# Two spectral mixing layers as one raw Bass kernel: DFT products, per-mode block MLP, inverse DFT with float32r hi/lo split, hand-placed semaphores

A Trainium2 kernel in raw Bass, reviewed for correctness before it was run.

## The reference

~~~python
import numpy as np
import jax
import jax.numpy as jnp
def _softmax(x, axis=-1):
    return jax.nn.softmax(x, axis=axis)
def _gelu(x):
    return jax.nn.gelu(x, approximate=True)
def _silu(x):
    return jax.nn.silu(x)
def _sigmoid(x):
    return jax.nn.sigmoid(x)
def _layernorm(x, axis=-1, eps=1e-05):
    m = jnp.mean(x, axis=axis, keepdims=True)
    v = jnp.var(x, axis=axis, keepdims=True)
    return (x - m) / jnp.sqrt(v + eps)
def _scatter_add(tgt, idx, src, axis=0):
    return tgt.at[idx].add(src)
def _segment_sum(src, seg, n):
    return jax.ops.segment_sum(src, seg, n)
kernel_name = 'mk_conv_seq_d2_conv_nhwc768_r2_0c302d'
def setup_inputs(seed: int=0):
    np.random.seed(seed)
    _w = jnp.asarray
    def _rec_inputs():
        import jax
        import jax.numpy as jnp
        _gk = jax.random.key(seed)
        x = -2.692e-05 + 0.9999 * jax.random.normal(jax.random.fold_in(_gk, 1), (4, 45, 90, 384), jnp.float32)
        return x
    x = _rec_inputs()
    def _L0_conv_setup():
        import jax, jax.numpy as jnp
        import numpy as np
        NUM_BLOCKS = 8
        BLOCK = 48
        FACTOR = 1
        LAM = 0.01
        FRAC = 1.0
        SCALE = 0.02
        def _softshrink(v, lam):
            return jnp.where(v > lam, v - lam, jnp.where(v < -lam, v + lam, 0.0))
        key = jax.random.key(seed)
        k1, k2, k3, k4, k5 = jax.random.split(key, 5)
        B, H, W, C = (4, 45, 90, 384)
        x = jax.random.normal(k1, (B, H, W, C), jnp.float32)
        w1 = SCALE * jax.random.normal(k2, (2, NUM_BLOCKS, BLOCK, BLOCK * FACTOR), jnp.float32)
        b1 = SCALE * jax.random.normal(k3, (2, NUM_BLOCKS, BLOCK * FACTOR), jnp.float32)
        w2 = SCALE * jax.random.normal(k4, (2, NUM_BLOCKS, BLOCK * FACTOR, BLOCK), jnp.float32)
        b2 = SCALE * jax.random.normal(k5, (2, NUM_BLOCKS, BLOCK), jnp.float32)
        return {'x': x, 'w1': w1, 'b1': b1, 'w2': w2, 'b2': b2}
    _L0_conv_all = _L0_conv_setup()
    _L0_conv_in = {k: v for k, v in _L0_conv_all.items() if k in ('w1', 'b1', 'w2', 'b2')}
    del _L0_conv_all
    def _L1_conv_setup():
        import jax, jax.numpy as jnp
        import numpy as np
        NUM_BLOCKS = 8
        SPARSITY = 0.01
        HARD_FRAC = 1.0
        HSF = 1
        SCALE = 0.02
        def _softshrink(v, lam):
            return jnp.sign(v) * jnp.maximum(jnp.abs(v) - lam, 0.0)
        key = jax.random.key(seed)
        ks = jax.random.split(key, 5)
        B, H, W, C = (4, 45, 90, 384)
        nb, bs = (NUM_BLOCKS, C // NUM_BLOCKS)
        x = jax.random.normal(ks[0], (B, H, W, C), jnp.float32)
        w1 = SCALE * jax.random.normal(ks[1], (2, nb, bs, bs * HSF), jnp.float32)
        b1 = SCALE * jax.random.normal(ks[2], (2, nb, bs * HSF), jnp.float32)
        w2 = SCALE * jax.random.normal(ks[3], (2, nb, bs * HSF, bs), jnp.float32)
        b2 = SCALE * jax.random.normal(ks[4], (2, nb, bs), jnp.float32)
        return {'x': x, 'w1': w1, 'b1': b1, 'w2': w2, 'b2': b2}
    _L1_conv_all = _L1_conv_setup()
    _L1_conv_in = {k: v for k, v in _L1_conv_all.items() if k in ('w1', 'b1', 'w2', 'b2')}
    del _L1_conv_all
    return {'x': x, 'L0_conv_w1': _L0_conv_in['w1'], 'L0_conv_b1': _L0_conv_in['b1'], 'L0_conv_w2': _L0_conv_in['w2'], 'L0_conv_b2': _L0_conv_in['b2'], 'L1_conv_w1': _L1_conv_in['w1'], 'L1_conv_b1': _L1_conv_in['b1'], 'L1_conv_w2': _L1_conv_in['w2'], 'L1_conv_b2': _L1_conv_in['b2']}
def reference(x, L0_conv_w1, L0_conv_b1, L0_conv_w2, L0_conv_b2, L1_conv_w1, L1_conv_b1, L1_conv_w2, L1_conv_b2):
    import jax
    import jax.numpy as jnp
    def _L0_conv_ref(x, w1, b1, w2, b2):
        import jax, jax.numpy as jnp
        import numpy as np
        NUM_BLOCKS = 8
        BLOCK = 48
        FACTOR = 1
        LAM = 0.01
        FRAC = 1.0
        SCALE = 0.02
        def _softshrink(v, lam):
            return jnp.where(v > lam, v - lam, jnp.where(v < -lam, v + lam, 0.0))
        B, H, W, C = x.shape
        xf = x.astype(jnp.float32)
        f = jnp.fft.fft2(xf, axes=(1, 2), norm='ortho')
        Xh = f.real - f.imag
        Wf = W // 2 + 1
        Xh = Xh[:, :, :Wf, :].reshape(B, H, Wf, NUM_BLOCKS, BLOCK)
        total = H // 2 + 1
        kept = int(total * FRAC)
        lo, hi = (total - kept, min(total + kept, H))
        Xk = Xh[:, lo:hi, :kept]
        o1 = jax.nn.relu(jnp.einsum('bhwni,nio->bhwno', Xk, w1[0]) + b1[0])
        o2 = jnp.einsum('bhwni,nio->bhwno', o1, w2[0]) + b2[0]
        spec = jnp.zeros((B, H, Wf, NUM_BLOCKS, BLOCK), jnp.float32)
        spec = spec.at[:, lo:hi, :kept].set(_softshrink(o2, LAM))
        spec = spec.reshape(B, H, Wf, C).astype(jnp.complex64)
        y = jnp.fft.ifft2(spec, s=(H, W), axes=(1, 2), norm='ortho').real
        return y.astype(x.dtype) + x
    def _L1_conv_ref(x, w1, b1, w2, b2):
        import jax, jax.numpy as jnp
        import numpy as np
        NUM_BLOCKS = 8
        SPARSITY = 0.01
        HARD_FRAC = 1.0
        HSF = 1
        SCALE = 0.02
        def _softshrink(v, lam):
            return jnp.sign(v) * jnp.maximum(jnp.abs(v) - lam, 0.0)
        bias = x
        B, H, W, C = x.shape
        nb, bs = (NUM_BLOCKS, C // NUM_BLOCKS)
        Wh = W // 2 + 1
        xf = jnp.fft.rfft2(x.astype(jnp.float32), axes=(1, 2), norm='ortho')
        xf = xf.reshape(B, H, Wh, nb, bs)
        total_modes = H // 2 + 1
        kept_modes = int(total_modes * HARD_FRAC)
        r0 = total_modes - kept_modes
        r1 = min(total_modes + kept_modes, H)
        c1 = min(kept_modes, Wh)
        xs = xf[:, r0:r1, :c1]
        xr, xi = (jnp.real(xs), jnp.imag(xs))
        mm = lambda a, w: jnp.einsum('bhwni,nio->bhwno', a, w)
        o1r = jax.nn.relu(mm(xr, w1[0]) - mm(xi, w1[1]) + b1[0])
        o1i = jax.nn.relu(mm(xi, w1[0]) + mm(xr, w1[1]) + b1[1])
        o2r = _softshrink(mm(o1r, w2[0]) - mm(o1i, w2[1]) + b2[0], SPARSITY)
        o2i = _softshrink(mm(o1i, w2[0]) + mm(o1r, w2[1]) + b2[1], SPARSITY)
        z = jnp.zeros((B, H, Wh, nb, bs), jnp.complex64)
        z = z.at[:, r0:r1, :c1].set((o2r + 1j * o2i).astype(jnp.complex64))
        y = jnp.fft.irfft2(z.reshape(B, H, Wh, C), s=(H, W), axes=(1, 2), norm='ortho')
        return y.astype(x.dtype) + bias
    def _gn(v, G=32, eps=1e-05):
        B_, H_, W_, C_ = v.shape
        g = v.reshape(B_, H_, W_, G, C_ // G)
        m = jnp.mean(g, axis=(1, 2, 4), keepdims=True)
        s = jnp.var(g, axis=(1, 2, 4), keepdims=True)
        return ((g - m) / jnp.sqrt(s + eps)).reshape(v.shape)
    def _ln_c(v, eps=1e-06):
        m = jnp.mean(v, axis=-1, keepdims=True)
        s = jnp.var(v, axis=-1, keepdims=True)
        return (v - m) / jnp.sqrt(s + eps)
    def _ln_t(v, eps=1e-05):
        m = jnp.mean(v, axis=-1, keepdims=True)
        s = jnp.var(v, axis=-1, keepdims=True)
        return (v - m) / jnp.sqrt(s + eps)
    def _to_tokens(v):
        B_, H_, W_, C_ = v.shape
        return v.reshape(B_, H_ * W_, C_)
    def _from_tokens(t, like):
        return t.reshape(like.shape)
    x = _L0_conv_ref(x, L0_conv_w1, L0_conv_b1, L0_conv_w2, L0_conv_b2)
    x = _L1_conv_ref(x, L1_conv_w1, L1_conv_b1, L1_conv_w2, L1_conv_b2)
    return x
_drawn_inputs = setup_inputs
def setup_inputs(seed=0):
    import zlib
    import numpy as np
    out = dict(_drawn_inputs(seed))
    spreads = {}
    factors = {'L0_conv_w1': 8.0,
     'L0_conv_b1': 8.0,
     'L0_conv_w2': 8.0,
     'L0_conv_b2': 8.0,
     'L1_conv_w1': 4.64,
     'L1_conv_b1': 8.0,
     'L1_conv_w2': 3.845,
     'L1_conv_b2': 3.753}
    for name, (base, spread) in spreads.items():
        noise = np.random.default_rng([zlib.crc32(name.encode()), seed]).standard_normal(out[name].shape)
        drawn = base * np.exp(spread * noise) if base else spread * noise
        out[name] = jnp.asarray(drawn.astype(out[name].dtype))
    for name, factor in factors.items():
        out[name] = (out[name] * factor).astype(out[name].dtype)
    return out
~~~

## The kernel

A first version; none has passed the check yet.

The kernel runs both spectral layers on four images, two resident in SBUF at a time, with every Fourier transform written as a product against constant cosine and sine matrices. For each layer it transforms along W and spills to DRAM. A skewed six-step loop then does the H transform, the two block-diagonal layers, softshrink and the inverse H transform. The inverse W transform is added to the resident image in place. Softshrink comes from a bias raised by LAM, a relu, and one min-then-subtract whose negative sign is folded into the inverse matrices. The inverse W product runs in float32r, with data and matrices split into high and low parts to keep fp32 accuracy.

~~~python
from contextlib import ExitStack
import numpy as np
import concourse.bass as bass
from concourse import mybir
F32 = mybir.dt.float32
F32R = mybir.dt.float32r
ALU = mybir.AluOpType
ACT = mybir.ActivationFunctionType
B, H, W, C = 4, 45, 90, 384
KW = (H // 2 + 1)
KWP = KW + 1
BS = 48
NBLK = C // BS
LAM = 0.01
HH = H // 2 + 1
T2 = 64
PR = T2 + H
SUBS = 2
ITERS = B // SUBS
STEPK = 4
STEPS = KWP // STEPK
NM = STEPK * H
HP = (H + 1) // 2
FCH = 3
NFC = -(-HP // FCH)
XCH = 9
NXC = H // XCH
NCONST = {}
def constants():
    w, kw = np.arange(W), np.arange(KWP)
    h, kh = np.arange(H), np.arange(H)
    norm = 1 / np.sqrt(H * W)
    live = (kw < KW)
    parts = {}
    def put(name, rows):
        full = np.zeros((128, rows.shape[1]))
        full[: rows.shape[0]] = rows
        parts[name] = full
    aw = 2 * np.pi * np.outer(w, kw) / W
    put("w_fwd", np.concatenate([np.cos(aw) * live, np.sin(aw) * live], 1))
    ah = 2 * np.pi * np.outer(h, kh) / H
    co, si = np.cos(ah) * norm, np.sin(ah) * norm
    pair = lambda a, b: np.stack([a, b], 1).reshape(2 * H, H)
    put("h_cas", pair(co + si, co - si))
    put("h_re", pair(co, -si))
    put("h_im", pair(-si, -co))
    ci, sn = -np.cos(ah.T) * norm, -np.sin(ah.T) * norm
    real = np.concatenate([ci[:, :HH], sn[:, :HH]], 1)
    up = np.zeros((PR, 2 * HH))
    up[T2:] = real
    put("u0_lo", real)
    put("u0_hi", up)
    both = np.zeros((PR, 2 * H))
    both[:H] = np.concatenate([ci, sn], 1)
    both[T2:] = np.concatenate([-sn, ci], 1)
    put("u1", both)
    for name, weight, sign in (("w_pos", live * 1.0, -1), ("w_neg", live * 1.0, 1), ("w_one", live * np.where(kw == 0, 1.0, 2.0), -1)):
        rows = np.stack([np.cos(aw.T) * weight[:, None], sign * np.sin(aw.T) * weight[:, None]], 1).reshape(2 * KWP, W)
        put(name, np.concatenate([rows, rows], 0))
    put("ident", np.eye(128))
    sign = np.ones((128, 1))
    sign[BS:2 * BS] = -1
    put("sign", sign)
    at, where = 0, {}
    for name, a in parts.items():
        where[name] = (at, a.shape[1])
        at += a.shape[1]
    return np.concatenate(list(parts.values()), 1).astype(np.float32), where
def spectral_layers(nc, x, l0_w1, l0_b1, l0_w2, l0_b2, l1_w1, l1_b1, l1_w2, l1_b2, const, out, where):
    ctx = ExitStack()
    with ctx:
        sb = lambda name, shape, dt=F32: ctx.enter_context(nc.sbuf_tensor(name, shape, dt))
        sem = lambda name: ctx.enter_context(nc.semaphore(name))
        scr_f = [nc.dram_tensor(f"scr_f{s}", (H, 2 * KWP, C), F32, kind="Internal").ap() for s in range(SUBS)]
        scr_i = [[nc.dram_tensor(f"scr_i{l}{s}", (2, 2 * KWP, (HH, H)[l], C), F32, kind="Internal").ap()
                  for s in range(SUBS)] for l in range(2)]
        img = [sb(f"img{s}", [128, H, C]) for s in range(SUBS)]
        cst = sb("cst", [128, const.shape[1]])
        K = {n: cst[:, a:a + m] for n, (a, m) in where.items()}
        iw_hi = {n: sb(f"{n}_hi", [128, W], F32R) for n in ("w_pos", "w_neg", "w_one")}
        iw_lo = {n: sb(f"{n}_lo", [128, W], F32R) for n in ("w_pos", "w_neg", "w_one")}
        w1 = [sb("w1_0", [2 * BS + 1, NBLK // 2, 2 * BS]), sb("w1_1", [2 * BS + 1, NBLK, 2 * BS])]
        w2 = [sb("w2_0", [2 * BS + 1, NBLK // 2, 2 * BS]), sb("w2_1", [2 * BS + 1, NBLK, 2 * BS])]
        jring = sb("jring", [128, 6, C], F32R)
        grow = sb("grow", [128, STEPK, C])
        z = sb("z", [128, 2, 2 * C])
        xt = sb("xt", [2 * BS + 1, NBLK, NM])
        o1 = sb("o1", [2 * BS + 1, NBLK, NM])
        ss = sb("ss", [112, 4, STEPK * 2, T2])
        late = sb("late", [128, 4 * 2 * NM + STEPK * C])
        fring = late[:, 0:2 * FCH * C].rearrange("p (k j c) -> p k j c", k=2, j=FCH)
        clip = late[:, 0:4 * 2 * NM].rearrange("p (q n) -> p q n", q=4)
        spec = late[:, 4 * 2 * NM:].rearrange("p (k c) -> p k c", k=STEPK)
        et = sb("et", [128, 2, 2, C], F32R)
        ps = ctx.enter_context(nc.psum_tensor("ps", [128, 8, 512], F32))
        c_ld, w_ld, w_ok = sem("const_loaded"), sem("weights_loaded"), sem("weights_ready")
        img_clr = [sem(f"img{s}_cleared") for s in range(SUBS)]
        ps_clr, wfix = sem("psum_cleared"), sem("weights_cleared")
        x_ld = [[sem(f"x{s}_{k}_loaded") for k in range(NXC)] for s in range(SUBS)]
        y_st = [[sem(f"y{s}_{k}_stored") for k in range(NXC)] for s in range(SUBS)]
        fw_mm, fw_act, fw_dve = sem("fw_product"), sem("fw_copied_act"), sem("fw_copied_dve")
        f_st = [sem(f"f_slot{k}_stored") for k in range(2)]
        mid = []
        for l in range(2):
            m = {n: sem(f"l{l}_{n}") for n in ("a_mm", "b_mm", "c_mm", "d_mm", "t_mm", "e_mm", "a_act", "a_dve",
                                               "b_act", "b_dve", "c_act", "c_dve", "d_clip", "d_ss", "t_act", "t_dve",
                                               "e_hi", "e_lo", "g_ld")}
            m["e_st"] = [sem(f"l{l}_e_slot{k}_stored") for k in range(2)]
            mid.append(m)
        j_ld = [[sem(f"j{l}_slot{k}_loaded") for k in range((2, 3)[l])] for l in range(2)]
        iw_mm, iw_add = sem("iw_product"), sem("iw_added")
        JS, JH, JC = (2, 3), (3, 2), (-(-HH // 3), -(-H // 2))
        uses = lambda l, k: len(range(k, JC[l], JS[l]))
        jobs_of = lambda l, c: (min(3 * c + 3, HP) if l == 0 else c + 1)
        def phases():
            for l in range(2):
                for kind in ("fwd", "mid", "inv"):
                    for s in range(SUBS):
                        yield kind, l, s
        def fw_count(it, l, s):
            return (it * 2 + l) * SUBS + s
        def mid_count(it, s, i):
            return (it * SUBS + s) * STEPS + i
        def skewed(eng, first, rest, both):
            first(0)
            with eng.Fori(1, STEPS) as i:
                both(i)
            rest(STEPS - 1)
        def inv_rows(l, j):
            if l == 0:
                return [j, H - j] if j else [0]
            return [2 * j, 2 * j + 1][: H - 2 * j]
        def dve_copy(dst, src):
            return nc.vector.tensor_copy(dst, src)
        def dve_relu(dst, src):
            return nc.vector.tensor_scalar(dst, src, 0.0, None, ALU.max)
        def dve_mid(dve, l, s, it):
            m, nb = mid[l], (2, 4)[l]
            def d_ss(n):
                for q in range(nb):
                    dve.wait_ge(m["d_clip"], n * nb + q + 1)
                    rows = (2 * BS, T2 + BS)[l]
                    for r in range(2):
                        part = slice(r * NM, (r + 1) * NM)
                        dst = ss[0:rows, 2 * q + r, 0:STEPK, 0:H] if l == 0 else ss[0:rows, q, r:2 * STEPK:2, 0:H]
                        last = nc.vector.scalar_tensor_tensor(
                            out=dst, in0=clip[0:rows, q, part].rearrange("p (k m) -> p k m", m=H), scalar=2 * LAM,
                            in1=ps[0:rows, 4 + q, part].rearrange("p (k m) -> p k m", m=H), op0=ALU.min, op1=ALU.subtract)
                    last.then_inc(m["d_ss"], 1)
            def e_lo(n):
                for q in range(nb):
                    dve.wait_ge(m["e_hi"], n * nb + q + 1)
                    rows = (T2 + 2 * HH, 2 * H)[l]
                    nc.vector.tensor_tensor(et[0:rows, q % 2, 1, :], ps[0:rows, 4 + q, 0:C],
                                            et[0:rows, q % 2, 0, :].bitcast(F32), ALU.subtract).then_inc(m["e_lo"], 1)
            def first(i):
                n = mid_count(it, s, i)
                for q in range(1, nb, 2):
                    a_copy(dve, dve_copy, l, n, q, "a_dve")
                for q in range(1, nb, 2):
                    b_copy(dve, dve_copy, l, n, q, "b_dve")
                for q in range(1, nb, 2):
                    c_relu(dve, dve_relu, l, n, q, "c_dve")
            def rest(i):
                n = mid_count(it, s, i)
                d_ss(n)
                for q in range(1, nb, 2):
                    t_copy(dve, dve_copy, l, n, q, "t_dve")
                e_lo(n)
            def both(i):
                n, o = mid_count(it, s, i), mid_count(it, s, i - 1)
                for q in range(1, nb, 2):
                    a_copy(dve, dve_copy, l, n, q, "a_dve")
                d_ss(o)
                for q in range(1, nb, 2):
                    b_copy(dve, dve_copy, l, n, q, "b_dve")
                for q in range(1, nb, 2):
                    t_copy(dve, dve_copy, l, o, q, "t_dve")
                for q in range(1, nb, 2):
                    c_relu(dve, dve_relu, l, n, q, "c_dve")
                e_lo(o)
            skewed(dve, first, rest, both)
        def copy_fwd(eng, j, ph):
            c = j // FCH
            rows = T2 + 2 * KWP if 2 * j + 1 < H else 2 * KWP
            if c >= 2:
                eng.wait_ge(f_st[c % 2], 32 * (ph * (NFC // 2) + c // 2))
            else:
                eng.wait_ge(f_st[c % 2], 32 * (ph * (NFC // 2)))
            eng.wait_ge(fw_mm, ph * HP + j + 1)
            dst, src = fring[0:rows, c % 2, j % FCH, :], ps[0:rows, j % 8, 0:C]
            if j % 2 == 0:
                nc.scalar.activation(dst, src, ACT.Copy).then_inc(fw_act, 1)
            else:
                nc.vector.tensor_copy(dst, src).then_inc(fw_dve, 1)
        def a_copy(eng, copy, l, n, q, done):
            nb = (2, 4)[l]
            eng.wait_ge(mid[l]["a_mm"], n * nb + q + 1)
            if l == 0:
                dst, src = z[0:PR, q, 0:C], ps[0:PR, q, 0:C]
            else:
                dst = z[0:PR, q // 2, :].rearrange("p (b r c) -> p b r c", r=2, c=BS)[:, :, q % 2, :]
                src = ps[0:PR, q, 0:C].rearrange("p (b c) -> p b c", c=BS)
            copy(dst, src).then_inc(mid[l][done], 1)
        def b_copy(eng, copy, l, n, q, done):
            nb = (2, 4)[l]
            eng.wait_ge(mid[l]["b_mm"], n * nb + q + 1)
            pair, b0, bank = (q, 0, 2 + q) if l == 0 else (q // 2, 4 * (q % 2), q)
            dst = xt[0:2 * BS, b0:b0 + 4, pair * 2 * H:(pair + 1) * 2 * H].rearrange("p b (k m) -> p b k m", k=2)
            src = ps[0:2 * BS, bank, :].rearrange("p (b k m) -> p b k m", b=4, k=2)[:, :, :, 0:H]
            copy(dst, src).then_inc(mid[l][done], 1)
        def c_relu(eng, relu, l, n, q, done):
            nb = (2, 4)[l]
            eng.wait_ge(mid[l]["c_mm"], n * nb + q + 1)
            dst = o1[0:2 * BS, 2 * q:2 * q + 2, :].rearrange("p b n -> p (b n)")
            relu(dst, ps[0:2 * BS, q, 0:2 * NM]).then_inc(mid[l][done], 1)
        def t_copy(eng, copy, l, n, q, done):
            nb = (2, 4)[l]
            eng.wait_ge(mid[l]["t_mm"], n * nb + q + 1)
            if l == 0:
                dst, src = spec[0:PR, q, :], ps[0:PR, 6 + q, 0:C]
            else:
                dst = spec[0:PR, q, :].rearrange("p (b c) -> p b c", c=BS)
                src = ps[0:PR, 4 + q, :].rearrange("p (b c) -> p b c", c=T2)[:, :, 0:BS]
            copy(dst, src).then_inc(mid[l][done], 1)
        def act_copy(dst, src):
            return nc.scalar.activation(dst, src, ACT.Copy)
        def act_relu(dst, src):
            return nc.scalar.activation(dst, src, ACT.Relu)
        def act_mid(act, l, s, it):
            m, nb = mid[l], (2, 4)[l]
            ph_b = fw_count(it, l, SUBS - 1)
            def d_clip(n):
                for k in range(2):
                    act.wait_ge(f_st[k], (ph_b + 1) * 32 * NFC // 2)
                for q in range(nb):
                    act.wait_ge(m["d_mm"], n * nb + q + 1)
                    rows = (2 * BS, T2 + BS)[l]
                    act_relu(clip[0:rows, q, :], ps[0:rows, 4 + q, 0:2 * NM]).then_inc(m["d_clip"], 1)
            def e_hi(n):
                for q in range(nb):
                    act.wait_ge(m["e_mm"], n * nb + q + 1)
                    if l == 0:
                        act.wait_ge(m["e_st"][q % 2], 32 * n)
                    else:
                        act.wait_ge(m["e_st"][q % 2], 32 * n + 16 * (q // 2))
                    rows = (T2 + 2 * HH, 2 * H)[l]
                    act_copy(et[0:rows, q % 2, 0, :], ps[0:rows, 4 + q, 0:C]).then_inc(m["e_hi"], 1)
            def first(i):
                n = mid_count(it, s, i)
                for q in range(0, nb, 2):
                    a_copy(act, act_copy, l, n, q, "a_act")
                for q in range(0, nb, 2):
                    b_copy(act, act_copy, l, n, q, "b_act")
                for q in range(0, nb, 2):
                    c_relu(act, act_relu, l, n, q, "c_act")
            def rest(i):
                n = mid_count(it, s, i)
                d_clip(n)
                for q in range(0, nb, 2):
                    t_copy(act, act_copy, l, n, q, "t_act")
                e_hi(n)
            def both(i):
                n, o = mid_count(it, s, i), mid_count(it, s, i - 1)
                for q in range(0, nb, 2):
                    a_copy(act, act_copy, l, n, q, "a_act")
                d_clip(o)
                for q in range(0, nb, 2):
                    b_copy(act, act_copy, l, n, q, "b_act")
                for q in range(0, nb, 2):
                    t_copy(act, act_copy, l, o, q, "t_act")
                for q in range(0, nb, 2):
                    c_relu(act, act_relu, l, n, q, "c_act")
                e_hi(o)
            skewed(act, first, rest, both)
        block = ctx.enter_context(nc.Block())
        @block.sync
        def _(sp):
            def load_x(b, s, k):
                sp.dma_start(img[s][0:W, k * XCH:(k + 1) * XCH, :],
                             x[b, k * XCH:(k + 1) * XCH].rearrange("h w c -> w h c")).then_inc(x_ld[s][k], 16)
            for s in range(SUBS):
                for k in range(NXC):
                    sp.wait_ge(img_clr[s], k + 1)
                    load_x(s, s, k)
            for it in range(ITERS):
                for kind, l, s in phases():
                    if kind == "fwd":
                        ph = fw_count(it, l, s)
                        for c in range(NFC):
                            j0, j1 = c * FCH, min((c + 1) * FCH, HP)
                            sp.wait_ge(fw_act, ph * 12 + (j1 + 1) // 2)
                            sp.wait_ge(fw_dve, ph * 11 + j1 // 2)
                            for t in range(2):
                                n = len(range(2 * j0 + t, min(2 * j1, H), 2))
                                dst = scr_f[s][2 * j0 + t:2 * j0 + t + 2 * n - 1:2].rearrange("h q c -> q h c")
                                sp.dma_start(dst, fring[t * T2:t * T2 + 2 * KWP, c % 2, 0:n, :]).then_inc(f_st[c % 2], 16)
                    if kind == "mid":
                        m = mid[l]
                        for i in range(STEPS):
                            n = (it * SUBS + s) * STEPS + i
                            nb = (2, 4)[l]
                            for q in range(nb):
                                sp.wait_ge(m["e_lo"], n * nb + q + 1)
                                if l == 0:
                                    for t in range(2):
                                        kk = STEPK * i + 2 * q + t
                                        dst = scr_i[0][s][:, 2 * kk:2 * kk + 2].rearrange("e u h c -> (u h) e c")
                                        sp.dma_start(dst, et[t * T2:t * T2 + 2 * HH, q % 2, :, :].bitcast(F32)).then_inc(m["e_st"][q % 2], 16)
                                else:
                                    kk = STEPK * i + q
                                    dst = scr_i[1][s][:, 2 * kk:2 * kk + 2].rearrange("e u h c -> (u h) e c")
                                    sp.dma_start(dst, et[0:2 * H, q % 2, :, :].bitcast(F32)).then_inc(m["e_st"][q % 2], 16)
                    if kind == "inv" and l == 1:
                        ph = fw_count(it, l, s)
                        for k in range(NXC + 1):
                            if k < NXC:
                                sp.wait_ge(iw_add, ph * HP + min(-(-(k + 1) * XCH // 2), HP))
                                sp.dma_start(out[it * SUBS + s, k * XCH:(k + 1) * XCH].rearrange("h w c -> w h c"),
                                             img[s][0:W, k * XCH:(k + 1) * XCH, :]).then_inc(y_st[s][k], 16)
                            if k > 0 and it + 1 < ITERS:
                                sp.wait_ge(y_st[s][k - 1], 16 * (it + 1))
                                load_x((it + 1) * SUBS + s, s, k - 1)
            for s in range(SUBS):
                for k in range(NXC):
                    sp.wait_ge(y_st[s][k], 16 * ITERS)
        @block.gpsimd
        def _(pool):
            clears = [(t[:, :, :], 0.0) for t in (w1[0], w1[1], w2[0], w2[1])]
            clears += [(grow[T2:128, :, :], 0.0), (jring[2 * BS:128, :, :].bitcast(F32), 0.0), (ss[:, :, :, :], 0.0),
                       (xt[2 * BS:2 * BS + 1, :, :], 1.0), (o1[2 * BS:2 * BS + 1, :, :], 1.0)]
            for n, (t, v) in enumerate(clears):
                nc.gpsimd.memset(t, v).then_inc(wfix, 1)
                pool.wait_ge(wfix, n + 1)
            for k in range(NXC):
                nc.gpsimd.memset(img[1][T2:128, k * XCH:(k + 1) * XCH, :], 0.0).then_inc(img_clr[1], 1)
                pool.wait_ge(img_clr[1], k + 1)
            for it in range(ITERS):
                for kind, l, s in phases():
                    ph = fw_count(it, l, s)
                    if kind == "mid":
                        m, nb = mid[l], (2, 4)[l]
                        for k in range(2):
                            pool.wait_ge(f_st[k], (ph + 1) * 32 * NFC // 2)
                        rows = scr_f[s].rearrange("h (e k) c -> (h e) k c", e=2)
                        for i in range(STEPS):
                            pool.wait_ge(m["a_mm"], mid_count(it, s, i) * nb)
                            pool.dma_start(grow[0:2 * H, :, :], rows[:, i * STEPK:(i + 1) * STEPK, :]).then_inc(m["g_ld"], 16)
                    if kind == "inv":
                        for k in range(2):
                            pool.wait_ge(mid[l]["e_st"][k], (mid_count(it, s, 0) + STEPS) * (32, 32)[l])
                        rows = scr_i[l][s].rearrange("e q h c -> (e q) h c")
                        for c in range(JC[l]):
                            h0, h1 = c * JH[l], min((c + 1) * JH[l], (HH, H)[l])
                            if c < JS[l]:
                                pool.wait_ge(iw_mm, ph * HP)
                            else:
                                pool.wait_ge(iw_mm, ph * HP + jobs_of(l, c - JS[l]))
                            k = c % JS[l]
                            pool.dma_start(jring[0:4 * KWP, k * JH[l]:k * JH[l] + h1 - h0, :].bitcast(F32),
                                           rows[:, h0:h1, :]).then_inc(j_ld[l][k], 16)
        @block.scalar
        def _(act):
            act.dma_start(cst[:, :], const).then_inc(c_ld, 16)
            act.wait_ge(wfix, 4)
            n = 2 * BS
            for t, a, b in ((w1[0], l0_w1, l0_b1), (w2[0], l0_w2, l0_b2)):
                for j in range(2):
                    act.dma_start(t[j * BS:(j + 1) * BS, :, j * BS:(j + 1) * BS],
                                  a[0, j::2].rearrange("n i o -> i n o")).then_inc(w_ld, 16)
                act.dma_start(t[n:n + 1, :, :], b[0:1].rearrange("a (q j) o -> a q (j o)", j=2)).then_inc(w_ld, 16)
            for t, a, b in ((w1[1], l1_w1, l1_b1), (w2[1], l1_w2, l1_b2)):
                for i in range(2):
                    for o in range(2):
                        act.dma_start(t[i * BS:(i + 1) * BS, :, o * BS:(o + 1) * BS],
                                      a[i ^ o].rearrange("n i o -> i n o")).then_inc(w_ld, 16)
                for o in range(2):
                    act.dma_start(t[n:n + 1, :, o * BS:(o + 1) * BS], b[o:o + 1]).then_inc(w_ld, 16)
            act.wait_ge(ps_clr, 1)
            with act.Fori(0, ITERS) as it:
                for kind, l, s in phases():
                    ph = fw_count(it, l, s)
                    if kind == "fwd":
                        for j in range(0, HP, 2):
                            copy_fwd(act, j, ph)
                    if kind == "mid":
                        act_mid(act, l, s, it)
        @block.vector
        def _(dve):
            nc.vector.memset(ps[:, :, :], 0.0).then_inc(ps_clr, 1)
            for k in range(NXC):
                nc.vector.memset(img[0][T2:128, k * XCH:(k + 1) * XCH, :], 0.0).then_inc(img_clr[0], 1)
            dve.wait_ge(c_ld, 16)
            for n in iw_hi:
                nc.vector.tensor_copy(iw_hi[n][:, :], K[n]).then_inc(w_ok, 1)
            dve.wait_ge(w_ld, 16 * 18)
            dve.wait_ge(w_ok, 3)
            for n in iw_hi:
                nc.vector.tensor_tensor(iw_lo[n][:, :], K[n], iw_hi[n][:, :].bitcast(F32), ALU.subtract).then_inc(w_ok, 1)
            for t in (w1[1], w2[1]):
                v = t[0:2 * BS, :, 0:BS]
                nc.vector.tensor_scalar(v, v, K["sign"][0:2 * BS, :], None, ALU.mult).then_inc(w_ok, 1)
            for t in w2:
                v = t[2 * BS:2 * BS + 1, :, :]
                nc.vector.tensor_scalar(v, v, LAM, None, ALU.add).then_inc(w_ok, 1)
            with dve.Fori(0, ITERS) as it:
                for kind, l, s in phases():
                    ph = fw_count(it, l, s)
                    if kind == "fwd":
                        for j in range(1, HP, 2):
                            copy_fwd(dve, j, ph)
                    if kind == "mid":
                        dve_mid(dve, l, s, it)
                    if kind == "inv":
                        for j in range(HP):
                            dve.wait_ge(iw_mm, ph * HP + j + 1)
                            hs = inv_rows(l, j)
                            bank = 2 * (j % 4)
                            if len(hs) == 1:
                                y, p = img[s][0:W, hs[0], :], ps[0:W, bank, 0:C]
                            else:
                                y, p = img[s][0:W, hs[0]:hs[1] + 1:hs[1] - hs[0], :], ps[0:W, bank:bank + 2, 0:C]
                            nc.vector.tensor_tensor(y, p, y, ALU.add).then_inc(iw_add, 1)
        @block.tensor
        def _(pe):
            mm = nc.tensor.matmul
            pe.wait_ge(c_ld, 16)
            pe.wait_ge(ps_clr, 1)
            pe.wait_ge(wfix, 9)
            def fwd(l, s, it):
                ph = fw_count(it, l, s)
                for j in range(HP):
                    for k in range(NXC):
                        if l == 0 and 2 * j <= k * XCH < 2 * j + 2:
                            pe.wait_ge(x_ld[s][k], 16 * (it + 1))
                    if j >= 8:
                        if j % 2 == 0:
                            pe.wait_ge(fw_act, ph * 12 + (j - 8) // 2 + 1)
                        else:
                            pe.wait_ge(fw_dve, ph * 11 + (j - 8) // 2 + 1)
                    for t in range(2):
                        h = 2 * j + t
                        if h < H:
                            last = mm(ps[t * T2:t * T2 + 2 * KWP, j % 8, 0:C], K["w_fwd"], img[s][:, h, :], start=True, stop=True)
                    last.then_inc(fw_mm, 1)
            def inv(l, s, it):
                ph = fw_count(it, l, s)
                if (l, s) == (0, 0):
                    pe.wait_ge(w_ok, 10)
                for j in range(HP):
                    c, at = (j // 3, j % 3) if l == 0 else (j, 0)
                    k = c % JS[l]
                    if at == 0:
                        before = it * SUBS + s
                        pe.wait_ge(j_ld[l][k], 16 * (before * uses(l, k) + c // JS[l] + 1))
                    if j >= 4:
                        pe.wait_ge(iw_add, ph * HP + j - 3)
                    elif s == 1:
                        pe.wait_ge(iw_add, ph * HP + min(j - 2, 0))
                    for t, _h in enumerate(inv_rows(l, j)):
                        n = ("w_pos", "w_neg")[t] if l == 0 else "w_one"
                        row = jring[:, k * JH[l] + (at if l == 0 else t), :]
                        mm(ps[0:W, 2 * (j % 4) + t, 0:C], iw_hi[n][:, :], row, start=True, stop=False)
                        last = mm(ps[0:W, 2 * (j % 4) + t, 0:C], iw_lo[n][:, :], row, start=False, stop=True)
                    last.then_inc(iw_mm, 1)
            def middle(l, s, it):
                m, nb = mid[l], (2, 4)[l]
                half = nb // 2
                def a_h(n):
                    pe.wait_ge(m["g_ld"], 16 * (n + 1))
                    pe.wait_ge(m["c_act"], n * half)
                    pe.wait_ge(m["c_dve"], n * half)
                    for q in range(nb):
                        pair, name = (q, "h_cas") if l == 0 else (q // 2, ("h_re", "h_im")[q % 2])
                        for t in range(2):
                            last = mm(ps[t * T2:t * T2 + H, q, 0:C], K[name], grow[:, 2 * pair + t, :], start=True, stop=True)
                        last.then_inc(m["a_mm"], 1)
                def b_transpose(n):
                    for q in range(nb):
                        pair, b0, bank = (q, 0, 2 + q) if l == 0 else (q // 2, 4 * (q % 2), q)
                        if l == 0:
                            pe.wait_ge(m[("a_act", "a_dve")[q]], n + 1)
                        elif q % 2 == 0:
                            pe.wait_ge(m["a_act"], n * 2 + pair + 1)
                            pe.wait_ge(m["a_dve"], n * 2 + pair + 1)
                        for b in range(4):
                            last = nc.tensor.transpose(ps[0:2 * BS, bank, b * 128:b * 128 + PR],
                                                       z[0:PR, pair, (b0 + b) * 2 * BS:(b0 + b + 1) * 2 * BS], K["ident"][0:PR, 0:PR])
                        last.then_inc(m["b_mm"], 1)
                def c_block(n):
                    pe.wait_ge(m["b_act"], (n + 1) * half)
                    pe.wait_ge(m["b_dve"], (n + 1) * half)
                    for q in range(nb):
                        for b in range(2):
                            last = mm(ps[0:2 * BS, q, b * NM:(b + 1) * NM], w1[l][:, 2 * q + b, :], xt[:, 2 * q + b, :], start=True, stop=True)
                        last.then_inc(m["c_mm"], 1)
                def d_block(n):
                    pe.wait_ge(m["c_act"], (n + 1) * half)
                    pe.wait_ge(m["c_dve"], (n + 1) * half)
                    pe.wait_ge(m["e_lo"], n * nb)
                    for q in range(nb):
                        for r in range(2):
                            if l == 0:
                                last = mm(ps[0:2 * BS, 4 + q, r * NM:(r + 1) * NM], w2[0][:, 2 * q + r, :], o1[:, 2 * q + r, :], start=True, stop=True)
                            else:
                                for t in range(2):
                                    last = mm(ps[t * T2:t * T2 + BS, 4 + q, r * NM:(r + 1) * NM],
                                              w2[1][:, 2 * q + t, r * BS:(r + 1) * BS], o1[:, 2 * q + t, :], start=True, stop=True)
                        last.then_inc(m["d_mm"], 1)
                def t_transpose(n):
                    pe.wait_ge(m["d_ss"], (n + 1) * nb)
                    for q in range(nb):
                        rows, wide, bank = (2 * BS, 2 * BS, 6 + q) if l == 0 else (T2 + BS, 128, 4 + q)
                        for b in range(4):
                            modes = ss[0:rows, b, 2 * q:2 * q + 2, :].rearrange("p k m -> p (k m)")[:, 0:PR]
                            last = nc.tensor.transpose(ps[0:PR, bank, b * wide:b * wide + rows], modes, K["ident"][0:rows, 0:rows])
                        last.then_inc(m["t_mm"], 1)
                def e_h(n):
                    for q in range(nb):
                        eng = ("t_act", "t_dve")[q % 2]
                        pe.wait_ge(m[eng], n * half + q // 2 + 1)
                        if l == 0:
                            for t in range(2):
                                last = mm(ps[t * T2:t * T2 + 2 * HH, 4 + q, 0:C], K[("u0_lo", "u0_hi")[t]][0:PR, :],
                                          spec[0:PR, q, :], start=True, stop=True)
                        else:
                            last = mm(ps[0:2 * H, 4 + q, 0:C], K["u1"][0:PR, :], spec[0:PR, q, :], start=True, stop=True)
                        last.then_inc(m["e_mm"], 1)
                def first(i):
                    n = mid_count(it, s, i)
                    a_h(n)
                    b_transpose(n)
                    c_block(n)
                def rest(i):
                    n = mid_count(it, s, i)
                    d_block(n)
                    t_transpose(n)
                    e_h(n)
                def both(i):
                    n, o = mid_count(it, s, i), mid_count(it, s, i - 1)
                    a_h(n)
                    d_block(o)
                    b_transpose(n)
                    t_transpose(o)
                    c_block(n)
                    e_h(o)
                skewed(pe, first, rest, both)
            with pe.Fori(0, ITERS) as it:
                for kind, l, s in phases():
                    ph = fw_count(it, l, s)
                    if kind == "fwd":
                        pe.wait_ge(iw_add, (it * 2 + l) * SUBS * HP)
                        if s == 1:
                            pe.wait_ge(fw_act, ph * 12)
                            pe.wait_ge(fw_dve, ph * 11)
                        fwd(l, s, it)
                    if kind == "mid":
                        if s == 0:
                            pe.wait_ge(fw_act, (ph + 2) * 12)
                            pe.wait_ge(fw_dve, (ph + 2) * 11)
                        if l == 0 and s == 0:
                            pe.wait_ge(w_ok, 10)
                        middle(l, s, it)
                    if kind == "inv":
                        if s == 0:
                            pe.wait_ge(mid[l]["e_lo"], (it * SUBS + SUBS) * STEPS * (2, 4)[l])
                        inv(l, s, it)
    return nc
def kernel(**inputs):
    import concourse.bacc as bacc
    from concourse.bass_utils import run_bass_kernel_spmd
    nc = bacc.Bacc("TRN2", target_bir_lowering=False, num_devices=1)
    const, where = constants()
    arrays, args = {}, []
    names = ["x"] + [f"L{l}_conv_{n}" for l in range(2) for n in ("w1", "b1", "w2", "b2")]
    for name in names:
        arrays[name] = np.ascontiguousarray(inputs[name])
    arrays["const"] = const
    for name, a in arrays.items():
        args.append(nc.dram_tensor(name, a.shape, mybir.dt.from_np(a.dtype), kind="ExternalInput").ap())
    out = nc.dram_tensor("y", (B, H, W, C), F32, kind="ExternalOutput").ap()
    spectral_layers(nc, *args, out, where)
    r = run_bass_kernel_spmd(nc, [arrays], core_ids=[0])
    return r.results[0]["y"]
~~~

## The check

The check is the build for the chip, then a run in the instruction-level simulator with its race detector on. The run must end, and the outputs must be finite and agree with the reference within bounds. The ways it can end:

A. it passes
B. a data race: two accesses to the same memory (SBUF, PSUM or DRAM) that nothing orders, a PSUM bank conflict among them
C. a semaphore race: a wait that different increments can meet, or an increment or clear that is not ordered with a wait and can change what the wait sees
D. deadlock or hang: instructions wait on each other for ever, whether the build finds the cycle, the simulator stops, or the run times out
E. NaN or inf turns up in an output or on the way
F. wrong values: finite, but they differ from the reference by more than the check allows
G. a read of memory that was never written or still holds another tile's data, or an access out of bounds
H. the build refuses the kernel: no space, an operand or instruction that the hardware rules do not allow, or a check of the builder such as low-precision accumulation
I. the chip stops the program with an error

## The review, before the run

**Space.** The tensors take about 211,936 bytes per partition: 138,240 for `img`, the rest for the others. With 32-byte padding that is about 212,100. The Trainium skill's SBUF page leaves about 208 KiB (212,992) after the descriptor scratch, so it fits narrowly. PSUM is exactly the eight banks. About 81 semaphores are declared.

**Forward phase.**
- Job j uses bank `j % 8`. The wait `fw_act >= ph*12 + (j-8)//2 + 1`, or its DVE twin, covers the reader of job j-8. Twelve even and eleven odd jobs match 12 and 11.
- `fring` slots get four chunks of 32 per phase. `32 * (ph * (NFC // 2) + c // 2)` is exactly the earlier uses, so only one chunk per slot is in flight.
- The short last chunk (rows 42, 44 and 43) slices correctly.

**`late` overlay.** `clip` and `spec` lie over `fring`.
- `d_clip` waits for both `f_st` at `(ph_b+1)*128`. DVE's `spec` writes follow through `d_clip` and `d_ss`.
- In the other direction, the next `fring` write needs `fw_mm`. PE issues that only after `iw_add`, which DVE reaches after its last `clip` read.

**Middle, layer 0.** a and c use banks 0-1, b uses 2-3, d and e use 4-5, t uses 6-7.
- `a_h(n)` waits for `c_act` and `c_dve` at `n*half`.
- `d_block` waits for `e_lo >= n*nb`.
- `t_transpose` waits for every `d_ss`.

**Middle, layer 1.** a, b and c share banks 0-3; d, t and e share 4-7.
- `b_transpose` waits for both copies of the pair before it overwrites those two banks.
- `e_h` q waits for t copy q.
- ACT and DVE read the same d or e bank only in turn, through `d_clip` and `e_hi`.

**Single-buffered `z`, `xt`, `o1`, `ss`, `grow`.** Each overwrite follows a PE increment issued after the last matmul that read the buffer. The skewed order has no cycle: everything awaited in `both(i)` is produced earlier in the same list, in the previous trip or, for `f_st`, in the forward phases.

**`et`.** Layer 0 adds 32 per step per slot from two DMAs. Layer 1 adds 16 twice, and `32*n + 16*(q//2)` separates the two uses.

**Inverse.**
- The `jring` waits `ph*HP + jobs_of(l, c-JS)` match PE's consumption, and `uses(l,k)` matches the loads per slot.
- For s=1, jobs 0, 1, 2 reuse the banks of jobs 20, 21, 22. The thresholds ph*23-2, -1, 0 are exact; job 3 reuses job 19's banks.
- Output chunk thresholds are 5, 9, 14, 18, 23. Job 4, which straddles rows 8 and 9, is included before the first store. Reload waits for `y_st`.

**Setup counts.** There are 18 weight DMAs, 10 `w_ok` increments and 9 `wfix`; all match. `iw_lo` waits for `w_ok >= 3` before reading `iw_hi`.

**Uninitialised data.** `ps` is cleared whole, so the stale rows 45-63 are finite. `grow` and `jring` pad rows and the unused `ss` columns are zeroed. `xt` and `o1` row 96 is 1. Rows 90-127 of `img` are zero.

**Arithmetic.**
- Re-Im gives A(c+s)+B(c-s), as in `h_cas`.
- min(relu(v), 2·LAM) - v is minus softshrink; `ci` and `sn` carry the minus.
- Layer 0 mirrors h to 45-h with `w_neg`. Layer 1 doubles kw > 0.
- The padded kw=23 is killed by `live`. The sign flip on rows 48-95 gives the complex product.
- Hi and lo rows against hi and lo matrices recover the full product.

**Operands.** Engine accesses start at partition 0, 64 or 96. No VectorE instruction takes two PSUM tensors, and no matmul output crosses a bank.

**Least trust.** The builder's acceptance is the weakest point. `jring` is float32r but filled through `.bitcast(F32)` DMAs. `(ph_b + 1) * 32 * NFC // 2` divides a loop expression. SBUF has under 1 KiB to spare. None of these is shown to be refused.

Chances: A 59%, B 9%, C 3%, D 4%, E 2%, F 6%, G 3%, H 13%, I 1%.

Forecast: A

## The result

The version passed the check.

## Why

The check ran the build and the simulator with its race detector, and the outputs agreed. No earlier try and no run with a part removed is shown, so each slip below is reasoned from the code and marked not run.

**`late` overlay.** `fring` fills 2,304 words per partition, so it covers all of `clip` and part of `spec`. When layer work for s=0 begins, stores of the s=1 forward chunks may still be reading `fring`. `d_clip` waits on both slots for `(ph_b + 1) * 32 * NFC // 2`, with `ph_b = fw_count(it, l, SUBS - 1)`. Each phase adds four chunks of 32 per slot, which is 128, so both forward phases must be stored. Using `s` in place of `SUBS - 1` would let ACT overwrite rows still being stored (not run).

**Inverse banks.** Job j uses banks `2 * (j % 4)` and the next one. `pe.wait_ge(iw_add, ph * HP + j - 3)` covers the same pair four jobs back. At the start of s=1, jobs 0, 1 and 2 take the banks of jobs 20, 21 and 22. `min(j - 2, 0)` gives ph*23-2, -1 and 0, each just enough. Job 3 reuses job 19's banks, already covered. One less in those thresholds would let PE write a bank that DVE still reads (not run).

**Layer 1 banks 0-3.** Products a, the b transposes and c share them. `b_transpose` writes banks q and q+1 after waiting for `a_act` and `a_dve` at `n * 2 + pair + 1`. `c_block` waits for all b copies, and the next `a_h` waits for all c copies. Waiting on `a_act` alone would leave an odd bank open to a write during DVE's read, and `z` half filled (not run).

**Skewed single buffers.** PE order is `a_h(n)`, `d_block(o)`, `b_transpose(n)`, `t_transpose(o)`, `c_block(n)`, `e_h(o)`. So `c_mm(n)` follows the matmuls that read `o1` for o, and `b_mm(n)` follows the previous `c_block`, which read `xt`. `a_mm(n)` follows the transposes that read `z`. ACT and DVE wait on exactly these counts before overwriting.

**DMA counts.** Two DMAs add to one `e_st` slot per layer-0 step. ACT waits for `32 * n` before refilling it, so all earlier increments have landed and no later DMA can stand in for an unfinished one. `f_st` follows the same rule with `32 * (ph * (NFC // 2) + c // 2)`. `g_ld` has one load in flight, because Pool waits on `a_mm`.

**Values.** `ps` is cleared once, so rows 45-63 of the H products stay finite. After the b transposes they are columns, and the b copies drop them with `0:H`. The pads of `grow`, `jring`, `img` and `ss` are cleared too. The minus sign of min(relu(v), 2·LAM) - v is undone by the minus signs in `ci` and `sn`.

**Builder.** The build accepted 211,936 bytes of tensors per partition before padding, the floor division on a loop expression, and the float32r `jring` filled through `.bitcast(F32)`.

The evidence does not settle how much error the float32r split leaves, how near the bounds the outputs came, or which waits are redundant.

## On a chip

The pass does not show how the float32r products round on a chip, nor whether real DMA and engine timing exposes an ordering that the simulator did not exercise; nothing shown settles either. PSUM bank sharing matters there: by the Trainium skill's PSUM page, two engines on one bank and quadrant at once raise an error and mostly give wrong data, and here the hand-written waits, with each engine's program order, have to prevent that.

## The review in hindsight

The forecast was right. The step that decided it was counting increments against thresholds where a bank or slot changes hands between phases: "The thresholds ph*23-2, -1, 0 are exact; job 3 reuses job 19's banks." The treatment of the `late` overlay in both directions was equally decisive, since that is where unrelated phases share bytes.

One passage was thinner than the rest. "Each overwrite follows a PE increment issued after the last matmul that read the buffer" closes `z`, `xt`, `o1`, `ss` and `grow` in one sentence and quotes no wait. The claim holds, but the order inside `both` had to be set against each copy's wait to show it.

The three builder doubts were named as open and given 13%. The build accepted all three, and the lines printed could not have decided the first two beforehand; the space count had already come out as a narrow fit.

## What to carry to other kernels

When a buffer or bank is handed from one phase to the next, compute the wait threshold for the first few jobs of the new phase against the last jobs of the old one, since a steady-state formula may not cover them. When two views share bytes, find the order in both directions and include DMA stores still reading. By the Trainium skill's page on DMA bandwidth and descriptors, DMAs in flight on one semaphore can fill each other's counts, so check, for every wait, whether a later DMA on the same semaphore could supply part of its count.
